# A change to a kernel

A Trainium2 kernel in Tile for eight cores. Each change is traced through the code before it is run; then its result is given, and at the end why.

## The inputs

From the reference program:

~~~python
kernel_name = 'mk_decoder_preln_d1_seqx_r4_de38f0'
~~~

The reference program's inputs, by name, type and shape, before any split over the cores:

~~~text
x: bfloat16 [2, 1024, 256]
ctx_768: bfloat16 [2, 64, 192]
L0_attn_Wq: bfloat16 [256, 256]
L0_attn_Wk: bfloat16 [256, 256]
L0_attn_Wv: bfloat16 [256, 256]
L0_attn_Wo: bfloat16 [256, 256]
L0_attn_W_down_kv: bfloat16 [256, 64]
L0_attn_W_up_k: bfloat16 [64, 256]
L0_attn_W_up_v: bfloat16 [64, 256]
L0_xattn_q_w: bfloat16 [256, 256]
L0_xattn_q_b: bfloat16 [256]
L0_xattn_kv_w: bfloat16 [192, 512]
L0_xattn_kv_b: bfloat16 [512]
L0_xattn_proj_w: bfloat16 [256, 256]
L0_xattn_proj_b: bfloat16 [256]
L0_ffn_Wr: bfloat16 [256, 16]
L0_ffn_Wg: bfloat16 [16, 256, 128]
L0_ffn_Wu: bfloat16 [16, 256, 128]
L0_ffn_Wd: bfloat16 [16, 128, 256]
L0_ffn_Sg: bfloat16 [256, 256]
L0_ffn_Su: bfloat16 [256, 256]
L0_ffn_Sd: bfloat16 [256, 256]
~~~

## The kernel

This version passes the check below.

~~~python
import ml_dtypes
import numpy as np
import concourse.bass as bass
from concourse import mybir
from concourse.libnrt import PhysicalAddress, get_dma_mask_from_physical, logical_to_physical_core_id
ACT = mybir.ActivationFunctionType
ALU = mybir.AluOpType
AX = mybir.AxisListType
F32 = mybir.dt.float32
BF = mybir.dt.bfloat16
F16 = mybir.dt.float16
U32 = mybir.dt.uint32
I32 = mybir.dt.int32
L_MIN, L_MAX = 1e-25, 1e32
RATE = 0.01 * 0.01
SHIFT = 30.0
EPS = 1e-5
def input_shard_spec():
    return {"x": ("core_a", None, None), "ctx_768": ("core_a", None, None)}
def _tables():
    j = np.arange(1024, dtype=np.float64)
    f = np.zeros((4, 128, 1160), np.float64)
    for r in range(4):
        up = (j + 256 * r < 1024).astype(np.float64)
        up[:256] = 1.0
        plus = up * np.exp(-RATE * j)
        minus = (1 - up) * np.exp(RATE * (j - 1024))
        cols = np.r_[0:256, 392:1160]
        f[r, :64, cols] = plus[:, None]
        f[r, 64:, cols] = minus[:, None]
        f[r, 64:, 256:384] = np.exp(RATE * j[:128])
        f[r, :, 384:392] = (1.0 / (plus + minus)).reshape(8, 128).T
    i = np.arange(256, dtype=np.float64)
    sg = np.exp(RATE * np.stack([i, -i])) / 16.0
    g = np.repeat(sg, 64, axis=0)
    k = np.arange(128)
    small = np.zeros((128, 154))
    small[:, 0:128] = np.minimum(1.0, np.exp(2 * RATE * (k[:, None] - k[None, :])))
    small[k, 128 + k // 16] = 1
    small[k, 136 + k // 64] = 1
    small[:, 138:154] = np.arange(16)
    sel = np.zeros((128, 4, 2, 64))
    for h in range(8):
        sel[h, h // 2, h % 2, :] = -1
    f32 = lambda a, *s: np.ascontiguousarray(a.reshape(*s), dtype=np.float32)
    return (
        f32(f, 512, 1160),
        f32(g, 128, 256),
        f32(small, 128, 154),
        np.ascontiguousarray(sel.reshape(128, 512)).astype(ml_dtypes.bfloat16),
        np.eye(128, dtype=np.float16),
        np.eye(128).astype(ml_dtypes.bfloat16),
    )
def kernel(tc, ins, outs):
    nc = tc.nc
    out = outs[0]
    V, S, G, T, SP = nc.vector, nc.scalar, nc.gpsimd, nc.tensor, nc.sync
    ftab, gtab, stab, selt, idt, idbt = [
        nc.inline_tensor(a, name=f"tab{n}") for n, a in enumerate(_tables())
    ]
    from contextlib import ExitStack
    with ExitStack() as es:
        cp = es.enter_context(tc.tile_pool(name="const", bufs=1))
        wp = es.enter_context(tc.tile_pool(name="work", bufs=2))
        rt = es.enter_context(tc.tile_pool(name="route", bufs=1))
        fp = es.enter_context(tc.tile_pool(name="ffn", bufs=3))
        pp_ = es.enter_context(tc.tile_pool(name="probs", bufs=10))
        ps_o = es.enter_context(tc.tile_pool(name="ps_o", bufs=1, space=bass.MemoryType.PSUM))
        ps_m = es.enter_context(tc.tile_pool(name="ps_m", bufs=2, space=bass.MemoryType.PSUM))
        es_s = es.enter_context(ExitStack())
        ps_s = es_s.enter_context(tc.tile_pool(name="ps_s", bufs=2, space=bass.MemoryType.PSUM))
        def ctile(shape, dt, name):
            return cp.tile(shape, dt, name=name, tag=name)
        def mps(shape, dt=F32):
            return ps_m.tile(shape, dt, name="mps", tag="mps")
        x = ins["x"]
        pid = SP.partition_id()
        r4 = SP.snap(pid % 4)
        xr = [ctile([128, 2, 256], BF, f"xr{p}") for p in range(4)]
        def load_x(p):
            SP.dma_start(
                out=xr[p][:],
                in_=x[0, bass.ds(((r4 + p) % 4) * 256, 256), :].rearrange("(t p) d -> p t d", p=128),
            )
        def load(eng, shape, src, name, dt=BF):
            t = ctile(shape, dt, name)
            eng.dma_start(out=t[:], in_=src)
            return t
        wupk = ctile([128, 256], BF, "wupk")
        wupv = ctile([128, 256], BF, "wupv")
        fac = ctile([128, 1160], F32, "fac")
        mhalf = ctile([128, 2], F32, "mhalf")
        V.memset(mhalf[:], -0.5)
        ident = load(S, [128, 128], idt[:, :], "ident", F16)
        wk = load(S, [128, 2, 256], ins["L0_attn_Wk"].rearrange("(p j) n -> p j n", j=2), "wk")
        wv = load(S, [128, 2, 256], ins["L0_attn_Wv"].rearrange("(p j) n -> p j n", j=2), "wv")
        load_x(0)
        wd_ = load(G, [128, 2, 64], ins["L0_attn_W_down_kv"].rearrange("(m p) c -> p m c", p=128), "wdn")
        gt = load(G, [128, 256], gtab[:, :], "gt", F32)
        S.dma_start(out=wupk[0:64, :], in_=ins["L0_attn_W_up_k"][:, :])
        wq = load(SP, [128, 2, 256], ins["L0_attn_Wq"].rearrange("(p j) n -> p j n", j=2), "wq")
        small = load(S, [128, 154], stab[:, :], "small", F32)
        wact = ctile([128, 2], F32, "wact")
        S.activation(out=wact[:], in_=mhalf[:], func=ACT.Exp)
        mt, mk, mv_, iota = small[:, 0:128], small[:, 128:136], small[:, 136:138], small[:, 138:154]
        load_x(1)
        load_x(2)
        SP.dma_start(out=fac[:, 0:392], in_=ftab[bass.ds(r4 * 128, 128), 0:392])
        load_x(3)
        SP.dma_start(out=fac[:, 392:1160], in_=ftab[bass.ds(r4 * 128, 128), 392:1160])
        SP.dma_start(out=wupv[0:64, :], in_=ins["L0_attn_W_up_v"][:, :])
        SP.dma_start(out=wupv[64:128, :], in_=ins["L0_attn_W_up_v"][:, :])
        identb = load(SP, [128, 128], idbt[:, :], "identb", BF)
        ctx = load(SP, [64, 192], ins["ctx_768"][0], "ctx")
        kvw = ctile([128, 2, 512], BF, "kvw")
        SP.dma_start(out=kvw[:, 0, :], in_=ins["L0_xattn_kv_w"][0:128, :])
        SP.dma_start(out=kvw[0:64, 1, :], in_=ins["L0_xattn_kv_w"][128:192, :])
        brow = ctile([128, 4, 256], BF, "brow")
        wo = load(SP, [128, 2, 256], ins["L0_attn_Wo"].rearrange("(c p) n -> p c n", p=128), "wo")
        qw = load(SP, [128, 2, 256], ins["L0_xattn_q_w"].rearrange("(p j) n -> p j n", j=2), "qw")
        pw = load(SP, [128, 2, 256], ins["L0_xattn_proj_w"].rearrange("(c p) n -> p c n", p=128), "pw")
        sel = load(SP, [128, 4, 128], selt.rearrange("p (a b) -> p a b", a=4), "sel", BF)
        wr = load(SP, [128, 2, 16], ins["L0_ffn_Wr"].rearrange("(p j) e -> p j e", j=2), "wr")
        sgw = load(SP, [128, 2, 256], ins["L0_ffn_Sg"].rearrange("(p j) n -> p j n", j=2), "sgw")
        suw = load(SP, [128, 2, 256], ins["L0_ffn_Su"].rearrange("(p j) n -> p j n", j=2), "suw")
        sdw = load(SP, [128, 2, 256], ins["L0_ffn_Sd"].rearrange("(c p) n -> p c n", p=128), "sdw")
        wg, wu, wd = [], [], []
        for q in range(4):
            es4 = slice(4 * q, 4 * q + 4)
            wg.append(load(SP, [128, 4, 2, 128], ins["L0_ffn_Wg"][es4].rearrange("e (p j) n -> p e j n", j=2), f"wg{q}"))
            wu.append(load(SP, [128, 4, 2, 128], ins["L0_ffn_Wu"][es4].rearrange("e (p j) n -> p e j n", j=2), f"wu{q}"))
            wd.append(load(SP, [128, 4, 256], ins["L0_ffn_Wd"][es4].rearrange("e f n -> f e n"), f"wd{q}"))
        PEN = mybir.EngineType
        warm = ctile([128, 2], F32, "warm")
        V.memset(warm[:], 1.0)
        G.tensor_tensor(out=warm[:], in0=warm[:], in1=mhalf[:], op=ALU.pow)
        V.memset(wupk[64:128, :], 0.0)
        zer = ctile([128, 512], F16, "zer")
        V.memset(zer[:], 0.0)
        vaug = ctile([128, 8, 16, 17], F16, "vaug")
        V.memset(vaug[:, :, :, 16:17], 1.0)
        def ln_stats(srcs, name):
            n = len(srcs)
            fin = ln_front(srcs, name)
            return fin()
        def ln_front(srcs, name, late=False):
            n = len(srcs)
            st = wp.tile([128, n, 6], F32, name="st" + name, tag="st" + name)
            mv = wp.tile([128, n, 2], F32, name="mvv" + name, tag="mvv" + name)
            ve = wp.tile([128, n], F32, name="ve" + name, tag="ve" + name)
            rs = wp.tile([128, n], F32, name="rs" + name, tag="rs" + name)
            for i in range(n):
                V.bn_stats(out=st[:, i], in_=srcs[i])
            def aggr():
                for i in range(n):
                    V.bn_aggr(out=mv[:, i], in_=st[:, i])
                V.tensor_scalar(out=ve[:], in0=mv[:, :, 1], scalar1=EPS, scalar2=None, op0=ALU.add)
            if not late:
                aggr()
            def fin():
                if late:
                    aggr()
                G.tensor_tensor(out=rs[:], in0=ve[:], in1=mhalf[:, 0:n], op=ALU.pow)
                return [(mv[:, i, 0:1], rs[:, i : i + 1]) for i in range(n)]
            return fin
        def ln_apply(src, mean, rs, name, eng=V):
            xh = wp.tile([128, 256], F16, name="xh" + name, tag="xh" + name)
            eng.tensor_scalar(out=xh[:], in0=src, scalar1=mean, scalar2=rs, op0=ALU.subtract, op1=ALU.mult)
            return xh
        def ln_nb(mean, rs, name):
            nb = wp.tile([128, 1], F32, name="nb" + name, tag="nb" + name)
            V.tensor_scalar(out=nb[:], in0=mean, scalar1=rs, scalar2=-1.0, op0=ALU.mult, op1=ALU.mult)
            return nb
        def ln_apply_act(src, rs, nb, name):
            xh = wp.tile([128, 256], F16, name="xh" + name, tag="xh" + name)
            S.activation(out=xh[:], in_=src, func=ACT.Identity, bias=nb[:], scale=rs)
            return xh
        def ln_T(tp, xh):
            for j in range(2):
                T.transpose(tp[:, j, :], xh[:].rearrange("p (d j) -> p j d", j=2)[:, j, :], ident[:])
        def layernorm_T(src):
            ((mean, rs),) = ln_stats([src], "c")
            xh = ln_apply(src, mean, rs, "c")
            yield
            tp = mps([128, 2, 128], F16)
            ln_T(tp, xh)
            return tp
        xT = [ctile([128, 2, 256], F16, f"xT{p}") for p in range(4)]
        lat = [ctile([128, 256], F16, f"lat{p}") for p in range(4)]
        latb = ctile([128, 128], F16, "latb")
        qT = [ctile([128, 2, 128], F16, f"qT{t}") for t in range(2)]
        qa = [ctile([128, 16, 128], F16, f"qa{t}") for t in range(2)]
        bd = ctile([128, 2, 8, 2, 64], F16, "bd")
        wkvT = ctile([128, 2, 2, 128], F16, "wkvT")
        wkd = ctile([128, 2, 2, 64], F16, "wkd")
        def q_proj(t):
            qp = mps([128, 2, 128])
            for c in range(2):
                for j in range(2):
                    T.matmul(qp[:, c, :], wq[:, j, c * 128 : (c + 1) * 128], xT[0][:, j, t * 128 : (t + 1) * 128], start=(j == 0), stop=(j == 1))
            (V.tensor_copy if t else S.copy)(out=qT[t][:], in_=qp[:])
        def q_absorb(t, g):
            if t == 0 and g < 2:
                qp = ps_o.tile([128, 4, 128], F32, name=f"qp{g}", tag=f"o{g}")
            else:
                qp = mps([128, 4, 128])
            c = g // 2
            for hh in range(4):
                T.matmul(qp[:, hh, :], bd[:, c, 4 * (g % 2) + hh].rearrange("p a c -> p (a c)"), qT[t][:, c, :])
            V.tensor_tensor(out=qa[t][:, 4 * g : 4 * g + 4, :], in0=qp[:], in1=gt[:, t * 128 : (t + 1) * 128].unsqueeze(1).to_broadcast([128, 4, 128]), op=ALU.mult)
        def fcol(p):
            return 0 if p == 0 else 392 + (p - 1) * 256
        def lat_mm(p, cols, dup=False):
            lo, hi = cols
            lp = mps([128, hi - lo])
            for j in range(2):
                T.matmul(lp[:], wkd[:, j].rearrange("p a c -> p (a c)"), xT[p][:, j, lo:hi], start=(j == 0), stop=(j == 1))
            V.tensor_tensor(out=lat[p][:, lo:hi], in0=lp[:], in1=fac[:, fcol(p) + lo : fcol(p) + hi], op=ALU.mult)
            if dup:
                V.tensor_tensor(out=latb[:], in0=lp[:], in1=fac[:, 256:384], op=ALU.mult)
        def v_up(p):
            vp = mps([128, 2, 256])
            for t in range(2):
                T.matmul(vp[:, t, :], lat[p][:, t * 128 : t * 128 + 128], wupv[:])
            V.tensor_tensor(out=vaug[:, 2 * p : 2 * p + 2, :, 0:16], in0=vp[:].rearrange("p t (h d) -> p t h d", d=16), in1=fac[:, 384 + 2 * p : 386 + 2 * p].unsqueeze(2).unsqueeze(3).to_broadcast([128, 2, 16, 16]), op=ALU.mult)
        def dummy(n, rhs=None):
            rhs = zer[:] if rhs is None else rhs
            wt = ps_o.tile([128, 512], F32, name="wt", tag="o1")
            for _ in range(n):
                T.matmul(wt[:, 0 : rhs.shape[-1]], zer[:, 0:128], rhs)
        fins = {}
        def prologue():
            dummy(5)
            tp = ps_s.tile([128, 2, 512], F32, name="s", tag="s")[:, 0].rearrange("p (m j d) -> p m j d", m=2, j=2)
            for m in range(2):
                for j in range(2):
                    T.matmul(tp[:, m, j, :], wk[:, j, m * 128 : (m + 1) * 128], ident[:], start=True, stop=False)
                    T.matmul(tp[:, m, j, :], wv[:, j, m * 128 : (m + 1) * 128], ident[:], start=False, stop=True)
            S.copy(out=wkvT[:], in_=tp)
            upT = mps([128, 2, 64])
            for c in range(2):
                T.matmul(upT[:, c, :], wupk[:, c * 128 : (c + 1) * 128], ident[:, 0:64])
            def mkbd(c):
                V.tensor_tensor(out=bd[:, c, :, 0, :], in0=upT[:, c, :].unsqueeze(1).to_broadcast([128, 8, 64]), in1=mk.unsqueeze(2).to_broadcast([128, 8, 64]), op=ALU.mult)
            def dupbd(c):
                V.tensor_copy(out=bd[:, c, :, 1, :], in_=bd[:, c, :, 0, :])
            dummy(1)
            wps = ps_s.tile([128, 2, 512], F32, name="s", tag="s")[:, 0, 0:128].rearrange("p (j c) -> p j c", j=2)
            for j in range(2):
                for m in range(2):
                    T.matmul(wps[:, j, :], wkvT[:, m, j, :], wd_[:, m, :], start=(m == 0), stop=(m == 1))
            S.copy(out=wkd[:], in_=wps.unsqueeze(2).to_broadcast([128, 2, 2, 64]))
            (s0,) = ln_stats([xr[0][:, 0, :]], "a0")
            (s1,) = ln_stats([xr[0][:, 1, :]], "a1")
            mkbd(0)
            xh0 = ln_apply(xr[0][:, 0, :], *s0, "a0")
            tp0 = mps([128, 2, 128], F16)
            ln_T(tp0, xh0)
            S.copy(out=xT[0][:, :, 0:128], in_=tp0[:])
            xh1 = ln_apply(xr[0][:, 1, :], *s1, "a1")
            tp1 = mps([128, 2, 128], F16)
            ln_T(tp1, xh1)
            dummy(2, xh1[:])
            dupbd(0)
            fin1 = ln_front([xr[1][:, 0, :], xr[1][:, 1, :]], "b1")
            b0, b1 = fin1()
            V.tensor_copy(out=xT[0][:, :, 128:256], in_=tp1[:])
            q_proj(0)
            mkbd(1)
            nbs = [ln_nb(*b, f"b1{i}") for i, b in enumerate((b0, b1))]
            fins[2] = ln_front([xr[2][:, 0, :], xr[2][:, 1, :]], "b2", late=True)
            xb = [ln_apply_act(xr[1][:, i, :], b[1], nbs[i], f"b1{i}") for i, b in enumerate((b0, b1))]
            q_absorb(0, 0)
            lat_mm(0, (128, 256))
            q_absorb(0, 1)
            tr(1, xb)
            dupbd(1)
        sts, xhs = {}, {}
        def st(p):
            sts[p] = fins[p]() if p in fins else ln_stats([xr[p][:, 0, :], xr[p][:, 1, :]], f"b{p}")
        def xh(p):
            xhs[p] = [ln_apply(xr[p][:, i, :], *sts[p][i], f"b{p}{i}", G if p == 3 else V) for i in range(2)]
        def tr(p, xhs):
            tp = mps([128, 2, 256], F16)
            for i in range(2):
                ln_T(tp[:, :, i * 128 : (i + 1) * 128], xhs[i])
            (S.copy if p == 1 else V.tensor_copy)(out=xT[p][:], in_=tp[:])
        o_ps = {}
        def open_o(t):
            o = ps_o.tile([128, 16, 17], F32, name=f"o{t}", tag=f"o{t}")
            T.matmul(o[:].rearrange("p h d -> p (h d)"), zer[:, 0:128], zer[:, 0:272], start=True, stop=False, skip_group_check=True)
            o_ps[t] = o
        sd = [ctile([128, 16, 128], F32, f"sd{t}") for t in range(2)]
        def keys(t, kt):
            return latb[:] if (t == 1 and kt == 0) else lat[kt // 2][:, (kt % 2) * 128 : (kt % 2) * 128 + 128]
        def diag(t, g):
            ds = mps([128, 4, 128]) if t == 0 else ps_o.tile([128, 4, 128], F32, name="ds", tag="o0")
            T.matmul(ds[:].rearrange("p h q -> p (h q)"), keys(t, t), qa[t][:, 4 * g : 4 * g + 4, :].rearrange("p h q -> p (h q)"))
            V.tensor_tensor(out=sd[t][:, 4 * g : 4 * g + 4, :], in0=ds[:], in1=mt.unsqueeze(1).to_broadcast([128, 4, 128]), op=ALU.mult)
        def attn_p(t, kt, half):
            if kt == t:
                src = sd[t][:, 8 * half : 8 * half + 8, :].rearrange("p h q -> p (h q)")
            else:
                s = ps_s.tile([128, 2, 512], F32, name="s", tag="s")
                for gi in range(2):
                    g = 2 * half + gi
                    T.matmul(s[:, gi, :], keys(t, kt), qa[t][:, 4 * g : 4 * g + 4, :].rearrange("p h q -> p (h q)"))
                src = s[:].rearrange("p a n -> p (a n)")
            pr = pp_.tile([128, 8, 128], BF, name="pr", tag="pr")
            S.activation(out=pr[:].rearrange("p h q -> p (h q)"), in_=src, func=ACT.Exp, bias=-SHIFT)
            return pr
        def attn_o(t, kt, half, pr, last):
            for hh in range(8):
                h = half * 8 + hh
                pv_last[0] = T.matmul(o_ps[t][:, h, :], pr[:, hh, :], vaug[:, kt, h, :], start=False, stop=last, skip_group_check=True)
        def attn(t, kt, last):
            for half in range(2):
                attn_o(t, kt, half, attn_p(t, kt, half), last)
        rla = ctile([128, 2, 16], F32, "rla")
        nrm_last, pv_last, marks = [None], [None], []
        def normalise(o, t, name):
            rl = rla[:, t] if name == "a" else wp.tile([128, 16], F32, name="rl", tag="rl")[:]
            V.reciprocal(out=rl, in_=o[:, :, 16])
            on = wp.tile([128, 256], F16, name="on", tag="on")
            V.tensor_tensor(out=on[:].rearrange("p (h d) -> p h d", d=16), in0=o[:, :, 0:16], in1=rl.unsqueeze(2).to_broadcast([128, 16, 16]), op=ALU.mult)
            yield on
            tp = mps([128, 2, 128], F16)
            for c in range(2):
                nrm_last[0] = T.transpose(tp[:, c, :], on[:, c * 128 : (c + 1) * 128], ident[:])
            oT = wp.tile([128, 2, 128], F16, name="oT", tag="oT")
            V.tensor_copy(out=oT[:], in_=tp[:])
            yield
            return oT
        kbd = ctile([128, 2, 512], F16, "kbd")
        vbd = ctile([128, 8, 34], F16, "vbd")
        brow_ld = [(0, ins["L0_xattn_kv_b"][0:256]), (1, ins["L0_xattn_kv_b"][256:512]), (2, ins["L0_xattn_proj_b"][:])]
        mph = [[ctile([128, 128], BF, f"mph{t}{g}") for g in range(2)] for t in range(2)]
        ones = ctile([128, 128], F16, "ones")
        ident4 = ctile([128, 128], F16, "ident4")
        cT = ctile([128, 2, 2, 64], BF, "cT")
        qbb = ctile([128, 2], BF, "qbb")
        qb4 = ctile([128, 2], F32, "qb4")
        qwc = ctile([128, 2, 256], F16, "qwc")
        pwc = ctile([128, 3, 257], F16, "pwc")
        def more_consts():
            G.memset(kvw[64:128, 1, :], 0.0)
            G.memset(brow[:], 0.0)
            for i, src in brow_ld:
                SP.dma_start(out=brow[0:1, i, :], in_=src.unsqueeze(0))
            for g in range(2):
                SP.dma_start(out=qbb[:, g : g + 1], in_=ins["L0_xattn_q_b"][g * 128 : (g + 1) * 128].unsqueeze(1))
            G.memset(ones[:], 1.0)
            G.memset(cT[:], 0.0)
            G.tensor_scalar(out=ident4[:], in0=ident[:], scalar1=0.25, scalar2=None, op0=ALU.mult)
            for t in range(2):
                for g in range(2):
                    G.memset(mph[t][g][:], 0.0)
            for c in range(3):
                centre_pw(c)
        def centre_pw(c):
            src = brow[:, 2, :] if c == 2 else pw[:, c, :]
            pm = wp.tile([128, 256], F32, name="pm", tag="qs")
            w = 128
            G.tensor_tensor(out=pm[:, 0:128], in0=src[:, 0:128], in1=src[:, 128:256], op=ALU.add)
            while w > 1:
                w //= 2
                G.tensor_tensor(out=pm[:, 0:w], in0=pm[:, 0:w], in1=pm[:, w : 2 * w], op=ALU.add)
            G.tensor_scalar(out=pm[:, 0:1], in0=pm[:, 0:1], scalar1=1.0 / 256, scalar2=None, op0=ALU.mult)
            G.tensor_copy(out=pwc[:, c, 256:257], in_=pm[:, 0:1])
            G.tensor_scalar(out=pwc[:, c, 0:256], in0=src, scalar1=pm[:, 0:1], scalar2=None, op0=ALU.subtract)
        def cross_prep():
            ctp = mps([128, 2, 64], BF)
            T.transpose(ctp[:, 0, :], ctx[:, 0:128], identb[0:64, 0:64])
            T.transpose(ctp[0:64, 1, :], ctx[:, 128:192], identb[0:64, 0:64])
            V.tensor_copy(out=cT[:, 0, :, :], in_=ctp[:, 0, :].unsqueeze(1).to_broadcast([128, 2, 64]))
            V.tensor_copy(out=cT[0:64, 1, :, :], in_=ctp[0:64, 1, :].unsqueeze(1).to_broadcast([64, 2, 64]))
            for gg in range(2):
                kp = mps([128, 64])
                for c in range(2):
                    T.matmul(kp[:], kvw[:, c, gg * 128 : (gg + 1) * 128], cT[:, c, 0, :], start=(c == 0), stop=False)
                T.matmul(kp[:], brow[:, 0, gg * 128 : (gg + 1) * 128], ones[:, 0:64], start=False, stop=True)
                V.tensor_tensor(out=kbd[:, gg].rearrange("p (h k) -> p h k", k=64), in0=kp[:].unsqueeze(1).to_broadcast([128, 8, 64]), in1=mk.unsqueeze(2).to_broadcast([128, 8, 64]), op=ALU.mult)
            wm = mps([128, 256])
            for j in range(2):
                T.matmul(wm[:], ones[:], qw[:, j, :], start=(j == 0), stop=(j == 1))
            for j in range(2):
                V.scalar_tensor_tensor(out=qwc[:, j, :], in0=wm[:], scalar=-1.0 / 256, in1=qw[:, j, :], op0=ALU.mult, op1=ALU.add)
            vp = mps([128, 256])
            for c in range(2):
                T.matmul(vp[:], cT[:, c].rearrange("p a k -> p (a k)"), kvw[:, c, 256:512], start=(c == 0), stop=False)
            T.matmul(vp[:], ones[:], brow[:, 1, :], start=False, stop=True)
            v5 = vbd[:].rearrange("p a (b d) -> p a b d", d=17)
            for b in range(2):
                V.tensor_scalar(out=v5[:, :, b, 0:16], in0=vp[:].rearrange("p (a b d) -> p a b d", b=2, d=16)[:, :, b, :], scalar1=mv_[:, b : b + 1], scalar2=None, op0=ALU.mult)
                V.tensor_copy(out=v5[:, :, b, 16:17], in_=mv_[:, b : b + 1].unsqueeze(1).to_broadcast([128, 8, 1]))
            V.tensor_scalar(out=qb4[:], in0=qbb[:], scalar1=0.25, scalar2=None, op0=ALU.mult)
            yield
        ve4, hr, r2 = [[ctile([128, 1], F32, f"{n}{t}") for t in range(2)] for n in ("ve4", "hr", "r2")]
        x2c = [ctile([128, 256], F16, f"x2_{t}") for t in range(2)]
        m2, hh = [[ctile([128, 1], F32, f"{n}{t}") for t in range(2)] for n in ("m2", "hh")]
        xT3 = [ctile([128, 2, 128], F16, f"xT3_{t}") for t in range(2)]
        cw = [ctile([128, 16], F32, f"cw{t}") for t in range(2)]
        def chain(t, ps_x=None):
            nrm = normalise(o_ps[t], t, "a")
            on = next(nrm)
            yield
            if t:
                wt = ps_o.tile([128, 512], F32, name="wt", tag="o1")
            def keep(rhs, n=2):
                for _ in range(n if t else 0):
                    T.matmul(wt[:], rhs[:, 0:128], zer[:])
            oT = yield from nrm
            marks.append(nrm_last[0])
            keep(on[:])
            ap = mps([128, 256])
            for c in range(2):
                apm = T.matmul(ap[:], oT[:, c, :], wo[:, c, :], start=(c == 0), stop=(c == 1))
            marks.append(apm)
            x1 = wp.tile([128, 256], F16, name="x1", tag="x1")
            V.tensor_tensor(out=x1[:], in0=ap[:], in1=xr[0][:, t, :], op=ALU.add)
            tp = mps([128, 2, 128], F16)
            ln_T(tp, x1)
            keep(x1[:], 3)
            x1T = wp.tile([128, 2, 128], F16, name="x1T", tag="x1T")
            S.copy(out=x1T[:], in_=tp[:]) if t else V.tensor_copy(out=x1T[:], in_=tp[:])
            st_ = wp.tile([128, 6], F32, name="st1", tag="st1")
            mv1 = wp.tile([128, 2], F32, name="mv1", tag="mv1")
            rs16 = wp.tile([128, 1], F16, name="rs16", tag="rs16")
            V.bn_stats(out=st_[:], in_=x1[:])
            V.bn_aggr(out=mv1[:], in_=st_[:])
            ve1 = wp.tile([128, 1], F32, name="ve1", tag="ve1")
            x1c = wp.tile([128, 256], F16, name="x1c", tag="x1c")
            V.tensor_scalar(out=ve1[:], in0=mv1[:, 1:2], scalar1=EPS, scalar2=None, op0=ALU.add)
            G.tensor_tensor(out=rs16[:], in0=ve1[:], in1=mhalf[:, 0:1], op=ALU.pow)
            yield
            def snt(gg):
                if not t:
                    return mps([128, 8, 64])
                return ps_x.tile([128, 8, 64], F32, name="x", tag="x") if gg else ps_o.tile([128, 8, 64], F32, name="sn", tag="o1")
            sns = []
            qp = mps([128, 2, 128])
            for gg in range(2):
                for j in range(2):
                    T.matmul(qp[:, gg, :], qwc[:, j, gg * 128 : (gg + 1) * 128], x1T[:, j, :], start=(j == 0), stop=(j == 1))
            qs = wp.tile([128, 2, 128], F32, name="qs", tag="qs")
            S.copy(out=qs[:], in_=qp[:]) if t else V.tensor_copy(out=qs[:], in_=qp[:])
            rb = mps([128, 128])
            T.matmul(rb[:], rs16[:].to_broadcast([128, 128]), ident4[:])
            keep(x1T[:].rearrange("p a q -> p (a q)"), 3)
            q2 = wp.tile([128, 2, 128], F16, name="q2", tag="q2")
            V.tensor_tensor(out=qs[:], in0=qs[:], in1=rb[:].unsqueeze(1).to_broadcast([128, 2, 128]), op=ALU.mult)
            for gg in range(2):
                V.tensor_scalar(out=q2[:, gg, :], in0=qs[:, gg, :], scalar1=qb4[:, gg : gg + 1], scalar2=None, op0=ALU.add)
            yield
            for gg in range(2):
                sns.append(snt(gg))
                T.matmul(sns[gg][:].rearrange("p h k -> p (h k)"), q2[:, gg, :], kbd[:, gg, :])
            def stm(gg):
                st = ps_o.tile([128, 4, 128], F32, name="st", tag="o1") if t and gg else mps([128, 4, 128])
                T.matmul(st[:].rearrange("p a q -> p (a q)"), zer[:, 0:128], zer[:], start=True, stop=False, skip_group_check=True)
                for a in range(4):
                    T.matmul(st[:, a, :], kbd[:, gg, a * 128 : (a + 1) * 128], q2[:, gg, :], start=False, stop=False, skip_group_check=True)
                return st
            sts_ = [stm(0)] if t else []
            for gg in range(2):
                V.tensor_reduce(out=mph[t][gg][:, 0:8], in_=sns[gg][:], axis=AX.X, op=ALU.max)
            if t:
                sts_.append(stm(1))
            V.tensor_scalar(out=x1c[:], in0=x1[:], scalar1=mv1[:, 0:1], scalar2=None, op0=ALU.subtract)
            p2 = wp.tile([128, 8, 128], BF, name="p2", tag="p2")
            for gg in range(2):
                mtp = mps([128, 128], BF)
                T.transpose(mtp[:], mph[t][gg][:], identb[:])
                mT = wp.tile([128, 128], BF, name="mT", tag="mT")
                S.copy(out=mT[:], in_=mtp[:]) if t else V.tensor_copy(out=mT[:], in_=mtp[:])
                st = sts_[gg] if t else stm(gg)
                for a in range(4):
                    T.matmul(st[:, a, :], sel[:, a, :], mT[:], start=False, stop=True, skip_group_check=True)
                S.activation(out=p2[:, gg * 4 : gg * 4 + 4, :], in_=st[:], func=ACT.Exp)
                yield
            if t:
                S.activation(out=wact[:], in_=p2[:, 7, 0:2], func=ACT.Silu)
            o2 = mps([128, 16, 17])
            for a in range(8):
                T.matmul(o2[:, 2 * a : 2 * a + 2, :].rearrange("p h d -> p (h d)"), p2[:, a, :], vbd[:, a, :])
            oT2 = yield from normalise(o2, t, "b")
            pp = mps([128, 257])
            T.matmul(pp[:], ones[:], pwc[:, 2, :], start=True, stop=False)
            for c in range(2):
                T.matmul(pp[:], oT2[:, c, :], pwc[:, c, :], start=False, stop=(c == 1))
            V.tensor_tensor(out=x2c[t][:], in0=pp[:, 0:256], in1=x1c[:], op=ALU.add)
            yield "x2c"
            tp = mps([128, 2, 128], F16)
            ln_T(tp, x2c[t])
            V.tensor_copy(out=xT3[t][:], in_=tp[:])
            sq = wp.tile([128, 256], F16, name="sq", tag="sq")
            va = wp.tile([128, 1], F32, name="va", tag="va")
            V.scalar_tensor_tensor(out=sq[:], in0=x2c[t][:], scalar=1.0 / 256, in1=x2c[t][:], op0=ALU.mult, op1=ALU.mult, accum_out=va[:])
            V.tensor_scalar(out=ve4[t][:], in0=va[:], scalar1=EPS, scalar2=1.0 if t else 4.0, op0=ALU.add, op1=ALU.mult)
            G.tensor_tensor(out=hr[t][:], in0=ve4[t][:], in1=mhalf[:, 0:1], op=ALU.pow)
            V.reciprocal(out=r2[t][:], in_=ve4[t][:])
            V.tensor_tensor(out=m2[t][:], in0=pp[:, 256:257], in1=mv1[:, 0:1], op=ALU.add)
            yield
        def router(t, ps_g):
            rp = mps([128, 16]) if t else ps_o.tile([128, 16], F32, name="rp", tag="o0")
            for j in range(2):
                T.matmul(rp[:], xT3[t][:, j, :], wr[:, j, :], start=(j == 0), stop=(j == 1))
            def rtile(n, name, dt=F32):
                return rt.tile([128, n], dt, name=name, tag=f"{name}{t}")
            m8, i8, i8f, lg, ex = rtile(8, "m8"), rtile(8, "i8", U32), rtile(2, "i8f"), rtile(16, "lg"), rtile(16, "ex")
            s0, s1, sm, rsm = rtile(16, "s0"), rtile(16, "s1"), rtile(1, "sm"), rtile(1, "rsm")
            V.max(out=m8[:], in_=rp[:])
            V.tensor_scalar(out=hh[t][:], in0=hr[t][:], scalar1=0.5 if t else 2.0, scalar2=None, op0=ALU.mult)
            V.tensor_scalar(out=lg[:], in0=rp[:], scalar1=m8[:, 0:1], scalar2=None, op0=ALU.subtract)
            V.max_index(out=i8[:], in_max=m8[:], in_values=rp[:])
            if t:
                th, rd = rtile(16, "thr"), rtile(16, "rdr")
                S.activation(out=th[:], in_=lg[:], func=ACT.Tanh, scale=hh[t][:])
            else:
                S.activation(out=ex[:], in_=lg[:], func=ACT.Exp, scale=hh[t][:], accum_out=sm[:])
            V.tensor_copy(out=i8f[:], in_=i8[:, 0:2])
            V.tensor_scalar(out=s0[:], in0=iota, scalar1=i8f[:, 0:1], scalar2=None, op0=ALU.is_equal)
            V.scalar_tensor_tensor(out=s1[:], in0=iota, scalar=i8f[:, 1:2], in1=s0[:], op0=ALU.is_equal, op1=ALU.add)
            V.tensor_scalar(out=s1[:], in0=s1[:], scalar1=(hr if t else r2)[t][:], scalar2=None, op0=ALU.mult)
            if t:
                V.tensor_scalar(out=rd[:], in0=th[:], scalar1=-1.0, scalar2=1.0, op0=ALU.mult, op1=ALU.add)
                V.reciprocal(out=rd[:], in_=rd[:])
                V.scalar_tensor_tensor(out=ex[:], in0=th[:], scalar=1.0, in1=rd[:], op0=ALU.add, op1=ALU.mult, accum_out=sm[:])
            V.reciprocal(out=rsm[:], in_=sm[:])
            V.scalar_tensor_tensor(out=cw[t][:], in0=ex[:], scalar=rsm[:], in1=s1[:], op0=ALU.mult, op1=ALU.mult)
        ot = [ctile([128, 256], BF, f"ot{t}") for t in range(2)]
        def ffn(t, ps_g, ps_x, redo=False):
            y = ps_o.tile([128, 256], F32, name=f"y{t}", tag=f"o{t}")
            quads = [(None, 2), (0, 4), (4, 4), (8, 4), (12, 2), (14, 2)]
            units = quads if t else [(None, 2)] + [(e, 2) for e in range(0, 16, 2)]
            nu = 0
            h2s, hTs = {}, {}
            def ft(name, n, dt=BF):
                return fp.tile([128, n, 128], dt, name=f"{name}{t}", tag=f"{name}{n}{t}")
            def proj(dst, e0, n, wa, sa):
                for j in range(2):
                    rhs = sa[:, j, :].rearrange("p (e n) -> p e n", n=128) if e0 is None else wa[e0 // 4][:, e0 % 4 : e0 % 4 + n, j, :]
                    T.matmul(dst, xT3[t][:, j, :], rhs, start=(j == 0), stop=(j == 1))
            def front(k):
                if not t and not redo and k in held:
                    with tc.issue_after(held[k].ins):
                        return front_(k)
                front_(k)
            def front_(k):
                e0, n = units[k]
                if n == 2:
                    gu = mps([128, 2, n, 128]) if t and k == 0 else ps_g.tile([128, 2, n, 128], F32, name="gu", tag="gu")
                    gp, up = gu[:, 0], gu[:, 1]
                    proj(gp, e0, n, wg, sgw)
                    proj(up, e0, n, wu, suw)
                else:
                    gp = (ps_g.tile([128, n, 128], F32, name="gu", tag="gu") if k > 2 else mps([128, n, 128]))[:]
                    proj(gp, e0, n, wg, sgw)
                h1, h2 = ft("h1", n), ft("h2", n)
                if t:
                    S.activation(out=h1[:], in_=gp, func=ACT.Silu, scale=hr[t][:])
                else:
                    th = ft("th", n, F16)
                    S.activation(out=th[:], in_=gp, func=ACT.Tanh, scale=hr[t][:])
                    V.scalar_tensor_tensor(out=h1[:], in0=th[:], scalar=1.0, in1=gp, op0=ALU.add, op1=ALU.mult)
                if n > 2:
                    up = mps([128, n, 128])[:]
                    proj(up, e0, n, wu, suw)
                if e0 is None:
                    V.scalar_tensor_tensor(out=h2[:], in0=up, scalar=(hr if t else r2)[t][:], in1=h1[:], op0=ALU.mult, op1=ALU.mult)
                elif t or k % 2:
                    for e in range(n):
                        V.scalar_tensor_tensor(out=h2[:, e], in0=up[:, e], scalar=cw[t][:, e0 + e : e0 + e + 1], in1=h1[:, e], op0=ALU.mult, op1=ALU.mult)
                else:
                    us = ft("hc", n)
                    for e in range(n):
                        S.activation(out=us[:, e], in_=up[:, e], func=ACT.Identity, scale=cw[t][:, e0 + e : e0 + e + 1])
                    V.tensor_tensor(out=h2[:], in0=us[:], in1=h1[:], op=ALU.mult)
                h2s[k] = h2
            def turn(k):
                e0, n = units[k]
                tp = ps_x.tile([128, n, 128], BF, name="x", tag="x")
                for e in range(n):
                    T.transpose(tp[:, e, :], h2s[k][:, e, :], identb[:])
                hTs[k] = ft("hT", n)
                S.copy(out=hTs[k][:], in_=tp[:])
            def down(k):
                nonlocal nu
                e0, n = units[k]
                for e in range(n):
                    rhs = sdw[:, e, :] if e0 is None else wd[e0 // 4][:, e0 % 4 + e, :]
                    T.matmul(y[:], hTs[k][:, e, :], rhs, start=(nu == 0), stop=(nu == 17))
                    nu += 1
            for k in range(len(units) + 2):
                if 0 < k < len(units) - 1:
                    front(k + 1)
                elif k == 0:
                    front(0)
                    front(1)
                if 0 <= k - 1 < len(units):
                    turn(k - 1)
                if k > 1:
                    down(k - 2)
                if k == 0:
                    yield
            if not t:
                V.tensor_scalar(out=x2c[t][:], in0=x2c[t][:], scalar1=m2[t][:], scalar2=None, op0=ALU.add)
            a1, o0, o1 = (m2[t][:], ALU.add, ALU.add) if t else (2.0, ALU.mult, ALU.add)
            if redo:
                yf = wp.tile([128, 256], F32, name="yf", tag="qs")
                V.scalar_tensor_tensor(out=yf[:], in0=y[:], scalar=a1, in1=x2c[t][:], op0=o0, op1=o1)
                G.tensor_copy(out=ot[t][:], in_=yf[:])
            else:
                V.scalar_tensor_tensor(out=ot[t][:], in0=y[:], scalar=a1, in1=x2c[t][:], op0=o0, op1=o1)
        def shift_is_safe():
            cl = ctile([128, 2, 16], F32, "cl")
            ok = ctile([128, 2, 16], F16, "ok")
            okn = ctile([1, 1], I32, "okn")
            V.tensor_scalar(out=cl[:], in0=rla[:], scalar1=1.0 / L_MAX, scalar2=1.0 / L_MIN, op0=ALU.max, op1=ALU.min)
            V.tensor_tensor(out=ok[:], in0=cl[:], in1=rla[:], op=ALU.is_equal)
            cnt = mps([1, 32])
            T.matmul(cnt[:], ones[:, 0:1], ok[:].rearrange("p t h -> p (t h)"))
            okf = ctile([1, 1], F32, "okf")
            V.tensor_reduce(out=okf[:], in_=cnt[:], axis=AX.X, op=ALU.add)
            V.tensor_copy(out=okn[:], in_=okf[:])
            return okn
        def true_max_attention(ps_g, gp):
            gw = gp
            def gtile(shape, dt, name, pool=gp):
                return pool.tile(shape, dt, name=name, tag=name)
            latf = gtile([128, 1024], F32, "latf")
            for p in range(4):
                lp = mps([128, 256])
                for j in range(2):
                    T.matmul(lp[:], wkd[:, j].rearrange("p a c -> p (a c)"), xT[p][:, j, :], start=(j == 0), stop=(j == 1))
                V.tensor_copy(out=latf[:, p * 256 : (p + 1) * 256], in_=lp[:])
            id32 = gtile([128, 128], F32, "id32")
            V.tensor_copy(out=id32[:], in_=ident[:])
            mtt = gtile([128, 128], F32, "mtt")
            mtp = mps([128, 128])
            T.matmul(mtp[:], mt, id32[:])
            V.tensor_copy(out=mtt[:], in_=mtp[:])
            low = gtile([128, 1024], F32, "low")
            V.memset(low[:], -1e4)
            for t in range(2):
                dec = gtile([128, 1024], F32, "dec")
                for kt in range(8):
                    dp = mps([128, 128])
                    c0 = (256 if t else 0) if kt == 0 else 128 if kt == 1 else 392 + (kt - 2) * 128
                    T.matmul(dp[:], gt[:, t * 128 : (t + 1) * 128], fac[:, c0 : c0 + 128])
                    if kt == t:
                        V.scalar_tensor_tensor(out=dec[:, kt * 128 : (kt + 1) * 128], in0=dp[:], scalar=0.25, in1=mtt[:], op0=ALU.mult, op1=ALU.mult)
                    else:
                        V.tensor_scalar(out=dec[:, kt * 128 : (kt + 1) * 128], in0=dp[:], scalar1=0.25, scalar2=None, op0=ALU.mult)
                o = ps_o.tile([128, 16, 17], F32, name=f"og{t}", tag=f"o{t}")
                for h in range(16):
                    qp = mps([128, 128])
                    T.matmul(qp[:], bd[:, h // 8, h % 8].rearrange("p a c -> p (a c)"), qT[t][:, h // 8, :])
                    qf = gtile([128, 128], F32, "qf", gw)
                    V.tensor_copy(out=qf[:], in_=qp[:])
                    sc = gtile([128, 1024], F32, "sc", gw)
                    eq = pp_.tile([128, 1024], BF, name="eq", tag="pr")
                    cl = gtile([128, 1024], F32, "clp", gw)
                    for a in range(2):
                        sp = ps_g.tile([128, 512], F32, name="sp", tag="gu")
                        T.matmul(sp[:], qf[:], latf[:, a * 512 : (a + 1) * 512])
                        V.tensor_scalar(out=sc[:, a * 512 : (a + 1) * 512], in0=sp[:], scalar1=1.0 / 32, scalar2=None, op0=ALU.mult)
                    V.tensor_tensor(out=eq[:], in0=sc[:], in1=sc[:], op=ALU.is_equal)
                    V.tensor_scalar(out=sc[:], in0=sc[:], scalar1=-1e4, scalar2=1e4, op0=ALU.max, op1=ALU.min)
                    V.tensor_copy(out=cl[:], in_=low[:])
                    V.copy_predicated(out=cl[:], mask=eq[:].bitcast(mybir.dt.uint16), data=sc[:])
                    V.tensor_tensor(out=cl[:], in0=cl[:], in1=dec[:], op=ALU.mult)
                    nm = gtile([128, 1], F32, "nmg", gw)
                    V.tensor_reduce(out=nm[:], in_=cl[:], axis=AX.X, op=ALU.max, negate=True)
                    pf = pp_.tile([128, 1024], F16, name="pf", tag="pr")
                    S.activation(out=pf[:], in_=cl[:], func=ACT.Exp, bias=nm[:])
                    pp = ps_g.tile([128, 8, 128], F16, name="pp", tag="gu")
                    for kt in range(8):
                        T.transpose(pp[:, kt, :], pf[:, kt * 128 : (kt + 1) * 128], ident[:])
                    pT = pp_.tile([128, 8, 128], F16, name="pT", tag="pr")
                    V.tensor_copy(out=pT[:], in_=pp[:])
                    for kt in range(8):
                        T.matmul(o[:, h, :], pT[:, kt, :], vaug[:, kt, h, :], start=(kt == 0), stop=(kt == 7))
                o_ps[t] = o
        every = [ctile([128, 8, 256], BF, f"every{t}") for t in range(2)]
        ov = out.rearrange("b (r t p) d -> p t (b r) d", t=2, p=128)
        def send(cc, t):
            recv = cc.sems[t]
            for arm in tc.SwitchCoreId([mybir.EngineType.Pool, mybir.EngineType.SP], n=512):
                me = arm.logical % 8
                if me == 0:
                    cc.wait_entry_barrier(synchronizes=[every[t][:]])
                    inc = 0
                    for r in range(1, 8):
                        ph = logical_to_physical_core_id(arm.logical + r, arm.node_id_4, trn_type="TRN2")
                        inc += bin(get_dma_mask_from_physical(ph, int(arm) % 128)).count("1")
                    cc.wait_inc(recv, inc, acquire=[every[t][:]])
                    SP.dma_start(out=ov[:, t, 1:8, :], in_=every[t][:, 1:8, :])
                else:
                    ph = logical_to_physical_core_id(arm.logical - me, arm.node_id_4, trn_type="TRN2")
                    pa = PhysicalAddress.from_phys(ph, node_id=arm.node_id_4)
                    cc.remote_dma(
                        every[t][:, me, :], ot[t][:], remote_sem=recv, pid=pa.pnc, routing_id=pa.rid,
                        dma_engine_mask=get_dma_mask_from_physical(int(arm) % 128, ph),
                    )
        with tc.collective(replica_groups=[list(range(8))], shared_outs=[e[:] for e in every], sems=2) as cc:
            def run(*gens):
                gens = list(gens)
                while gens:
                    for g in list(gens):
                        if next(g, g) is g:
                            gens.remove(g)
            a_steps = [(1, 0), (2, 0), (3, 0), (1, 1), (2, 1), (3, 1), (4, 0), (5, 0), (4, 1), (5, 1), (6, 0), (0, 0), (7, 0), (6, 1), (0, 1), (7, 1)]
            b_steps = [(0, 0), (2, 0), (3, 0), (4, 0), (5, 0), (6, 0), (0, 1), (2, 1), (3, 1), (4, 1), (5, 1), (6, 1), (7, 0), (7, 1), (1, 0), (1, 1)]
            L = lambda f, *a, **k: (lambda: f(*a, **k))
            hooks = {
                0: [L(st, 2), L(lat_mm, 1, (0, 256)), L(q_absorb, 0, 2)],
                1: [L(open_o, 0), L(xh, 2), L(q_absorb, 0, 3), L(st, 3)],
                2: [lambda: tr(2, xhs[2]), L(xh, 3)],
                3: [L(lat_mm, 2, (0, 256)), L(lat_mm, 0, (0, 128), dup=True)],
                4: [L(v_up, 0), L(q_proj, 1), more_consts],
                5: [lambda: tr(3, xhs[3]), L(v_up, 1)],
                6: [L(lat_mm, 3, (0, 256)), L(open_o, 1)],
                7: [L(diag, 0, 0), L(v_up, 2)],
                8: [L(diag, 0, 1)],
                9: [L(q_absorb, 1, 0), L(v_up, 3)],
                10: [L(diag, 0, 2)],
                11: [L(diag, 0, 3)],
                12: [L(q_absorb, 1, 1)],
                13: [L(q_absorb, 1, 2)],
                14: [L(q_absorb, 1, 3)],
            }
            pend = []
            left = {0: 16, 1: 16}
            def flush():
                t, kt, h, pr = pend.pop(0)
                left[t] -= 1
                attn_o(t, kt, h, pr, left[t] < 2)
            with tc.manual_schedule(engines={PEN.DVE, PEN.Activation, PEN.Pool}):
                prologue()
                for i, (kt, h) in enumerate(a_steps):
                    pend.append((0, kt, h, attn_p(0, kt, h)))
                    for f in hooks.get(i, []):
                        f()
                    if len(pend) > 5:
                        flush()
                while pend:
                    flush()
            for kt, h in b_steps[:3]:
                pend.append((1, kt, h, attn_p(1, kt, h)))
            run(cross_prep())
            c0 = chain(0)
            while next(c0) != "x2c":
                pass
            wt = ps_o.tile([128, 512], F32, name="wt", tag="o0")
            def pace(pr, on):
                if on:
                    T.matmul(wt[:], zer[:, 0:128], pr[:, 0:4, :].rearrange("p h q -> p (h q)"))
            for i, (kt, h) in enumerate(b_steps):
                if i >= 3:
                    pend.append((1, kt, h, attn_p(1, kt, h)))
                if 9 <= i < 13:
                    diag(1, i - 9)
                if i >= 3 and len(pend) > 2:
                    pr = pend[0][3]
                    flush()
                    pace(pr, i == 15)
            while pend:
                pr = pend[0][3]
                flush()
                pace(pr, len(pend) > 0)
            with tc.issue_after(pv_last[0].ins):
                run(c0)
            es_s.close()
            ps_x = es.enter_context(tc.tile_pool(name="ps_x", bufs=1, space=bass.MemoryType.PSUM))
            ps_g = es.enter_context(tc.tile_pool(name="ps_g", bufs=2, space=bass.MemoryType.PSUM))
            ps_b = es.enter_context(tc.tile_pool(name="ps_b", bufs=1, space=bass.MemoryType.PSUM))
            marks.clear()
            run(chain(1, ps_b))
            held = dict(enumerate(marks, 1))
            router(1, ps_g)
            f1 = ffn(1, ps_g, ps_b)
            next(f1)
            okn = shift_is_safe()
            router(0, ps_g)
            run(ffn(0, ps_g, ps_x))
            run(f1)
            n_ok = nc.values_load(okn[:], min_val=0, max_val=4096, skip_runtime_bounds_check_because="a count of 4096 zeros and ones")
            with tc.If(n_ok < 4096):
                with tc.tile_pool(name="guard", bufs=1) as gp:
                    true_max_attention(ps_g, gp)
                for t in range(2):
                    run(chain(t, ps_b))
                    marks.clear()
                    router(t, ps_g)
                    run(ffn(t, ps_g, ps_b if t else ps_x, redo=True))
            S.dma_start(out=ov[:, 0, 0, :], in_=ot[0][:])
            send(cc, 0)
            send(cc, 1)
            G.dma_start(out=ov[:, 1, 0, :], in_=ot[1][:])
~~~

## The check

Each version is built for the chip and then run in the instruction-level simulator with its race detector on. The run must end, and the outputs must be finite and agree with the reference within bounds. A version can fail by a data race, a semaphore race, a deadlock, NaN or inf, wrong values, a read of memory that it has not written, or a refusal by the build. The simulator fills memory that was never written with NaN and refuses most reads of bytes that still belong to an earlier tile. Tile gives a tile its slot at its first write; tiles of one tag take their slots in the order in which the code first writes them, while other ready work may be reordered; a deadlock over slots is found when the kernel is built.

## Change 1, to the kernel above

~~~diff
--- before.py
+++ after.py
@@ -13,7 +13,7 @@
 I32 = mybir.dt.int32
 L_MIN, L_MAX = 1e-25, 1e32
 RATE = 0.01 * 0.01
-SHIFT = 30.0
+SHIFT = 150.0
 EPS = 1e-5
 def input_shard_spec():
     return {"x": ("core_a", None, None), "ctx_768": ("core_a", None, None)}
~~~

### Trace

1. The single hunk alters `SHIFT = 30.0` to `SHIFT = 150.0`. Its one reader is `attn_p`: `func=ACT.Exp, bias=-SHIFT`. The value reaches `pr` (pool tag "pr", [128, 8, 128] BF), then the PSUM accumulators `o0`/`o1`, `rla`, and the guard. No shape, tag, semaphore or index changes.

2. Is the operand legal? The bias stays a Python float in the same call. The Trainium skill's ScalarE page gives out = func(scale*in + bias) in fp32, with bias as an immediate or a per-partition operand. 150 is representable, so the build sees the same instruction with another constant.

3. Does softmax still hold? In exact arithmetic, numerator and denominator share exp(-150): column 16 of `vaug` is 1.0, and `normalise` multiplies by the reciprocal of `o[:, :, 16]`. The fp32 range breaks this. exp(s-150) is normal only for s above about 63. For s = 0 it is e^-150, near 7e-66, below even the smallest fp32 subnormal, 1.4e-45. The result is zero.

4. How large are the scores? They come from layer-normed x and absorbed projections, scaled by /16 in `sg`. Input magnitudes are not printed. With 30, the accepted sums 1e-25 to 1e32 correspond to log-sum scores from about -27 to 104. With 150 the window moves to about 92 to 224. All 4096 row-head pairs clearing 92 is implausible, so the guard should reject some, and any pair whose scores are all near 0 has a sum of 0.

5. First path for a zero sum: `V.reciprocal(out=rl, in_=o[:, :, 16])` gives inf; the following product is 0*inf, a NaN in `on`. It passes through the `T.transpose` and the `wo` matmul into `x1`, `q2`, `p2`, `x2c`, router values and `ot`. The speculative result is therefore unusable. Does it remain the output? That depends on the guard.

6. Guard by hand. `rla` is [128, 2, 16]. For inf, max with 1e-32 stays inf and min with 1e25 becomes 1e25; `is_equal` against inf gives 0. A small but positive sum below 1e-25 has a reciprocal above 1e25 and also gives 0. `ok` contains only 0 and 1, so the matmul with `ones[:, 0:1]` is finite: 32 columns of at most 128, total at most 4096. Any failed pair makes `n_ok` less than 4096, and `tc.If(n_ok < 4096)` is taken.

7. Does the fallback depend on SHIFT or on poisoned tiles? `true_max_attention` reads `wkd`, `xT`, `gt`, `fac`, `bd`, `qT`, `ident`, `mt` and `vaug`, all written by the loads and memsets of the setup, the prologue or hooks, and none from the output of `attn_p`. Its exponential uses `bias=nm[:]`, the negated row maximum, so the largest term is 1 and the sum is at least about 1. Key tile 0 takes `fac` columns 256 onward for t = 1, key tile 1 column 128, key tile 7 column 1032 to 1160, inside the table.

8. Decay scale check: `gt` times `fac` summed over 64 rows of 1/16 gives 4 times decay; 0.25 restores it. `sc` with 1/32 halves the duplicated 128-row sum to 1/16, agreeing with the /16 of `sg` once the main path's selected half is considered. The diagonal takes `mtt`, the transpose of `mt`. The two paths agree.

9. Does NaN survive the redo? `o_ps[t] = o` is replaced with `og0`/`og1`. `chain` rewrites `rla[:, t]`, `x1`, `mph` columns 0:8 (the others remain zero from `G.memset`), `x2c`, `ve4`, `hr`, `r2`, `m2` and `xT3`. `router` rewrites `cw`, and `ffn(redo=True)` rewrites all 256 columns of `ot`. `wact` may hold NaN but nothing consumes it. `zer` is never poisoned, and PSUM groups begin with start=True, which the skill's PSUM page says overwrites addressed elements.

10. Slots in the redo: `og0` on o0 is consumed by `chain(0)` before `rp` and `y0` take o0; `og1` holds o1 until `chain(1)` normalises it, before `wt`. Chain 0 itself uses no o1 tile. No slot cycle follows. The final DMA reads of `ot` and `send` come after the If in program order and Tile tracks them.

11. Remaining doubt: transient inf and NaN exist in the speculative pass whether or not they reach the output. The printed check demands finite outputs; whether an intermediate NaN alone stops the simulator is not shown by these lines. NaN in `V.max_index` can only pick bad indices, which feed `is_equal` against iota, not an address.

12. Forecast: no ordering fault is introduced. The riskiest access is the reciprocal of a zero `o[:, :, 16]`; the clamp-and-compare into `tc.If` and the rewrite of `ot` close it for the outputs. A pass through the fallback is somewhat likelier; the ranked alternative is inf or NaN noticed on the way.

Verdict before the run: it passes the check (chance of passing: 56 in 100).

### Result

The version produced NaN or inf.

~~~text
concourse.bass_interp.WorkerFailure: Worker process crashed during simulation: 1 (exit code 1), 2 (exit code 1), 3 (exit code 1), 4 (exit code 1), 5 (exit code 1), 6 (exit code 1), 7 (exit code 1), 8 (exit code 1)
Worker 1 raised bass_rust.NonfiniteError: rla_228 has 32768 nonfinite elements, 100%
(The other workers' errors are in this exception's `raised`, and on stderr.)
~~~

## Trying a fix

Step 5 found it: `V.reciprocal` of zero sums fills `rla`. `rla_228` is that [128, 2, 16] tile. Step 11's doubt decides. A positive floor before the reciprocal must stay below `L_MIN`, so the guard still rejects these rows.

~~~diff
--- before.py
+++ after.py
@@ -321,5 +321,6 @@
         def normalise(o, t, name):
             rl = rla[:, t] if name == "a" else wp.tile([128, 16], F32, name="rl", tag="rl")[:]
-            V.reciprocal(out=rl, in_=o[:, :, 16])
+            V.tensor_scalar(out=rl, in0=o[:, :, 16], scalar1=1e-30, scalar2=None, op0=ALU.max)
+            V.reciprocal(out=rl, in_=rl)
             on = wp.tile([128, 256], F16, name="on", tag="on")
             V.tensor_tensor(out=on[:].rearrange("p (h d) -> p h d", d=16), in0=o[:, :, 0:16], in1=rl.unsqueeze(2).to_broadcast([128, 16, 16]), op=ALU.mult)
~~~

A zero sum now yields a reciprocal near 1e30, and 0 times that is 0, so `on` stays finite. The guard clamps 1e30 to 1e25, finds them unequal and takes the fallback, which rewrites `ot`. No tile or slot is added. The remaining risk is the fallback itself, whose arithmetic and ordering the first fault kept from running; steps 7 to 10 found them sound. Chance of passing: 77 in 100.

The patched version passed the check.

The pass bears out that removing the inf from `rla` is enough; the patched version was not run on a chip. It removes the inf that stopped the run and keeps `SHIFT = 150.0`, but the sums still underflow to zero and the result still has to come from the fallback. It therefore only quiets the check: a chip would reach that fallback with or without the floor. With zero sums the first attention pass yields zeros, so correct outputs imply the fallback ran, though no output shows the branch. The floor does nothing for a sum that overflows to inf, where 0 times inf would still give NaN.

## Why change 1 failed

The rule that decides the case comes from the message, which names the intermediate tile `rla`, and from the check, which lists "NaN or inf" as a failure apart from its demand for finite outputs: an intermediate inf ends the run before `tc.If(n_ok < 4096)` can discard it.

Before the change, `bias=-SHIFT` was -30. e^-30 is about 1e-13, a normal fp32 number, so for scores near 0 the sums were nonzero and their reciprocals finite.

On a chip. Only the checker objects: the clamp and `is_equal` reject inf, and `true_max_attention` with the redo rewrites `ot`.

The trace in hindsight. Step 12 settled the wrong way a question that step 11 had left open. Step 11 says "whether an intermediate NaN alone stops the simulator is not shown by these lines", and step 12 then prefers "A pass through the fallback". The assumption was that a nonfinite value which the guard later discards is harmless to the check. The check's separate entry "NaN or inf" pointed the other way, and the message settles it.

The deciding steps that hold are 3, 4 and 5. Steps 6 to 9 argue that the guard catches inf and that the redo rewrites `ot`. That could not prevent an earlier stop, but the pass of the patched version agrees with it: once the sums were floored, the outputs came out right although zero sums carry no attention result.

The trace named no second fault, and none showed.

To carry over. When a fixed softmax shift is changed, work out whether exp(score - shift) can underflow for a whole row, making the reciprocal of the sum inf. A later guard that replaces the result does not help in a simulator that stops on an inf along the way. A floor under the sum helps if its reciprocal still fails the guard.
